# A change to a kernel

A Trainium2 kernel in raw Bass for eight cores. Each change is traced through the code before it is run; then its result is given, and at the end why.

## The inputs

The reference program's inputs, by name, type and shape, before any split over the cores:

~~~text
L0_attn_hidden_states: float32 [1, 2048, 128]
L0_attn_Wq: float32 [128, 128]
L0_attn_bq: float32 [128]
L0_attn_Wk: float32 [128, 128]
L0_attn_bk: float32 [128]
L0_attn_Wv: float32 [128, 128]
L0_attn_bv: float32 [128]
L0_attn_Wo: float32 [128, 128]
L0_attn_bo: float32 [128]
L0_attn_rel_W: float32 [3, 256]
L0_attn_rel_b: float32 [3]
L0_attn_logical_bias: float32 [16, 3]
L0_attn_gate_W: float32 [16, 128]
L0_attn_gate_b: float32 [16]
L0_ffn_Wr1: float32 [128, 64]
L0_ffn_br1: float32 [64]
L0_ffn_ln_scale: float32 [64]
L0_ffn_ln_bias: float32 [64]
L0_ffn_Wr2: float32 [64, 8]
L0_ffn_br2: float32 [8]
L0_ffn_W1: float32 [8, 128, 1024]
L0_ffn_b1: float32 [8, 1024]
L0_ffn_W2: float32 [8, 512, 128]
L0_ffn_b2: float32 [8, 128]
~~~

## The kernel

This version passes the check below. Parts that the changes do not touch are left out, as marked.

~~~python
from contextlib import ExitStack
from dataclasses import dataclass
import concourse.bass as bass
from concourse import mybir
F32 = mybir.dt.float32
F16 = mybir.dt.float16
I32 = mybir.dt.int32
ALU = mybir.AluOpType
ACT = mybir.ActivationFunctionType
AX_X = mybir.AxisListType.X
P = 128
NCORES = 8
S, D = 2048, 128
H, HD = 16, 8
T = S // P
OWN = S // NCORES
QT = OWN // P
NS = 512
FC = S // NS
CT = NS // P
GROUPS, SIDES, GH = 4, 2, 2
SIDE = P // SIDES
# ... lines 23 to 26 left out
UQ = P // GH
UNITS = OWN // UQ
STEPS = UNITS * T
PAIRS = GROUPS * FC
MAXS = SIDES * PAIRS
HPS = H // SIDES
IB = 8
WHOLE_ROWS, ROWS = 4 * IB, 6 * IB
BLOCKS = P // IB // SIDES
HALVES = 2
CW = S // HALVES
JC = CW // P
# ... lines 39 to 42 left out
E, F = 8, 512
FT = F // P
# ... lines 45 to 62 left out
def build(nc, x, consts, w1, w2, out):
    a_dram = nc.dram_tensor("a_parts", [2, OWN, 4, H], F16, kind="Internal").ap()
    p_dram = nc.dram_tensor("p_parts", [QT * HALVES, P, 4, CW], F16, kind="Internal").ap()
# ... lines 66 to 137 left out
def layer(nc, sb, sem, g):
# ... lines 139 to 141 left out
    p_dram, a_dram, w1, w2, out = g["p_dram"], g["a_dram"], g["w1"], g["w2"], g["out"]
    with ExitStack() as ctx:
# ... lines 144 to 167 left out
        gtop = sb("gtop", [P, UNITS, HPS], F32, ctx)
        gparts = sb("gparts", [P, 2, QT, 2, 2, H], F16, ctx)
        ast = sb("ast", [P, QT * BLOCKS, H], F16, ctx)
        diag = sb("diag", [P, IB], F16, ctx)
        acur = sb("acur", [P, QT, BLOCKS * H, IB], F16, ctx)
        ex = sb("ex", [P, QT, 2, 2, NS], F32, ctx)
        prob = sb("prob", [P, QT, HALVES, 2, CW], F32, ctx)
        pp = sb("pp", [P, 2, 4, CW], F16, ctx)
        pst = sb("pst", [P, 2, BLOCKS, CW], F16, ctx)
        pst2 = ex[:, :, :, :, :].rearrange("p t a e n -> p (t a e n)").bitcast(F16).rearrange("p (b k) -> p b k", b=BLOCKS)
        stacks = {(0, 0): pst[:, 0], (0, 1): pst[:, 1], (1, 0): pst2, (1, 1): pst[:, 0]}
        kh = pst[:, 1, 0:2, :].rearrange("p a n -> p (a n)")
        kl = pst[:, 1, 2:4, :].rearrange("p a n -> p (a n)")
        mx = sb("mx", [P, MAXS], F32, ctx)
# ... lines 182 to 186 left out
        xn2 = sb("xn2", [P, QT, D], F32, ctx)
# ... lines 188 to 193 left out
        lgt = sb("lgt", [P, QT, E], F32, ctx)
        pairs = sb("pairs", [P, E, E], F32, ctx)
        same = sb("same", [P, E, E], F32, ctx)
        chosen = sb("chosen", [P, QT, E], F32, ctx)
        row = sb("row", [P, QT], F32, ctx)
        apart = sb("apart", [P, QT, E], F32, ctx)
        wts = sb("wts", [P, QT, E], F32, ctx)
        down_wts = sb("down_wts", [P, QT, E], F32, ctx)
        wtT = sb("wtT", [E, QT, P], F32, ctx)
        b1s = sb("b1s", [P, E, 2 * FT], F32, ctx)
        G = sb("G", [P, PACE, P], F32, ctx)
        hid = sb("hid", [P, 2, FT, P], F32, ctx)
        w1p = prob[:, :, :, :, :].rearrange("p t c r k -> p (t c r k)").bitcast(F16).rearrange(
            "p (e a n) -> p e a n", e=E, a=2)
        w2s = pst[:, 1].rearrange("p b k -> p (b k)").bitcast(F32).rearrange("p (e n d) -> p e n d", e=E, n=FT)
        w1raw = [xs[:, T - 2 * F // D:, :].rearrange("p t d -> p (t d)"), xT[:, S - 2 * F:]]
        names = ["first", "later", "bn", "rs", "xn", "xn_act", "tr", "xt", "kc", "kh", "kl", "units", "w_small", "w_q",
                 "w_nat", "w_rel", "q_ps", "qum", "qud", "qb", "nat_ps", "nat", "turn", "gexp", "w_top", "gate", "gparts", "zero_a", "a_out", "a_in",
# ... lines 212 to 218 stand in the diff
        for c in range(FC):
            s[f"x{c}"] = sem(f"a_x{c}", ctx)
        for half in range(HALVES):
            s[f"k_in{half}"] = sem(f"a_k_in{half}", ctx)
            for w in range(P // UQ):
                for v in range(SIDES):
                    s[f"st_in{half}{w}{v}"] = sem(f"a_st_in{half}{w}{v}", ctx)
                    if half:
                        s[f"st_late{half}{w}{v}"] = sem(f"a_st_late{half}{w}{v}", ctx)
        for w in range(P // UQ):
            s[f"p_out{w}"] = sem(f"a_p_out{w}", ctx)
        for t in range(QT):
            for name in ("ag", "rs", "h", "hrs", "hg", "r", "w"):
                s[f"{name}{t}"] = sem(f"e_{name}{t}", ctx)
# ... lines 233 to 238 stand in the diff
        OWN_QUERIES = (1, 2)
        NATURAL = 3
        BUSY_BANKS = (7, 3)
# ... lines 242 to 244 left out
        HIDDEN = QT * E * FT
# ... lines 246 to 248 left out
        def cols(c):
            return slice(c * NS, (c + 1) * NS)
        def unit(n):
            return divmod(n, P // UQ)
        def relation_sums(t, c):
            half, at = divmod(c, FC // HALVES)
            return prob[:, t, half, :, at * NS:(at + 1) * NS]
        def hidden(n):
            rest, ft = divmod(n, FT)
            t, e = divmod(rest, E)
            return t, e, ft, rest
        WHOLE = slice(0, CW)
        QUARTERS = (slice(0, NS), slice(NS, CW))
        def place(t, c, cols=None):
            return 2 * (0 if (t, c) == (0, 0) else 3 + c if t == 1 else 1 + QUARTERS.index(cols))
        max_banks = (psM[:, 0, :], psM[:, 1, :], psX[:, :])
        def half_of(t, c):
            return t * HALVES + c
        def parts_of(t, c):
            return pp[:, half_of(t, c) % 2].rearrange("p (r n) k -> p r n k", n=2)
        with nc.Block() as block:
            @block.sync
            def _(sp):
                xv = x_view(g["x"])
                for c in range(FC):
                    sp.dma_start(xs[:, CT * c:CT * (c + 1), :], xv[:, CT * c:CT * (c + 1), :]).then_inc(s[f"x{c}"], 16)
                sp.dma_start(cst[:, N_FIRST:], g["consts"][:, N_FIRST:]).then_inc(s["later"], 16)
                def stack_keys(half):
                    sp.wait_ge(s["kl"], 2 * (half + 1))
                    here = slice(half * CW, (half + 1) * CW)
                    for first, part in ((0, kh), (LOW_QUERIES, kh), (LOW_KEYS, kl)):
# ... lines 280 to 316 stand in the diff
                for z in range(2):
                    sp.dma_start(a_dram[z].rearrange("(t p) a h -> p t (a h)", p=P),
                                 gparts[:, z].rearrange("p t r n h -> p t (r n h)")).then_inc(s["a_out"], 16)
                stack_keys(1)
                sp.wait_ge(s["a_out"], 16 * 2)
                sp.wait_ge(s["zero_a"], 1)
                for z in range(2):
                    first, last = ((0, WHOLE_ROWS), (WHOLE_ROWS, ROWS))[z]
                    from_queries = a_dram[z][:, 0:4:1 + z].rearrange("(b v i) a h -> v (i a) b h", v=SIDES, i=IB)
                    for v in range(SIDES):
                        sp.dma_start(ast[v * SIDE + first:v * SIDE + last, :, :], from_queries[v]).then_inc(s["a_in"], 16)
                def load_w1(e):
                    if e == 0:
                        sp.wait_ge(s["xn"], FC * ON_DVE)
                        sp.wait_ge(s["xn_act"], FC * (CT - ON_DVE))
                    elif e == 1:
                        sp.wait_ge(s["kc"], FC)
                        sp.wait_ge(s["v_ps"], FC)
                        sp.wait_ge(s["b_ps"], 3 * FC)
# ... lines 336 to 356 stand in the diff
                sp.wait_ge(s["out"], 16 * QT)
            @block.gpsimd
            def _(pool):
# ... lines 360 to 390 left out
                def diagonal(n):
                    t, w = unit(n)
                    blocks = slice(n * UB, (n + 1) * UB)
                    rows = slice(w * UB * H, (w + 1) * UB * H)
                    nc.gpsimd.tensor_tensor(
                        acur[:, t, rows, :],
                        ast[:, blocks, :].rearrange("p b (h a) -> p (b h) a", a=1).to_broadcast([P, UB * H, IB]),
                        diag[:, :].rearrange("p (a i) -> p a i", a=1).to_broadcast([P, UB * H, IB]),
                        ALU.mult).then_inc(s["acur"], 1)
                def sums(t, c):
                    pool.wait_ge(s["ex"], EXPS * c + 4 * (t + 1))
                    a, added = relation_sums(t, c), s[("add_last", "add1")[t]]
                    nc.gpsimd.tensor_tensor(a, a, ex[:, t, c % 2, :, :], ALU.add).then_inc(added, 1)
                    if t == 1:
                        pool.wait_ge(added, c + 1)
                        nc.gpsimd.tensor_scalar(a, a, CAP, 0.0, ALU.min, ALU.max).then_inc(s["sum1"], 1)
                def lows(t, c, first=0, classes=2, cols=WHOLE):
                    end = first + classes
                    pool.wait_ge(s["hi"], place(t, c, cols) + end)
                    a = parts_of(t, c)
# ... lines 411 to 418 stand in the diff
                def queries(n):
                    full = [P, GROUPS, GH, UQ]
                    mine = qud[:, :, n * UQ:(n + 1) * UQ]
                    nc.gpsimd.tensor_tensor(qb[:, n], mine.rearrange("p g (a i) -> p g a i", a=1).to_broadcast(full),
                                            zm[:, :].rearrange("p (a z b) -> p a z b", a=1, b=1).to_broadcast(full),
                                            ALU.mult).then_inc(s["qb"], 1)
                pool.wait_ge(s["qud"], GROUPS)
                queries(0)
# ... lines 427 to 431 left out
                nc.gpsimd.tensor_tensor(gtop[:, :, :], gate2, dL[:, 2:3, H:].to_broadcast([P, UNITS, HPS]),
# ... lines 433 to 438 left out
                    twice = gated[:, t, :, :].rearrange("p r (a h) -> p r a h", a=1).to_broadcast([P, 2, 2, H])
                    pool.wait_ge(s["gparts"], t + 1)
                    nc.gpsimd.tensor_tensor(gparts[:, 1, t], twice, gparts[:, 0, t], ALU.subtract).then_inc(s["gparts"], 1)
# ... lines 442 to 462 stand in the diff
                b1 = C("b1").rearrange("p (e n) -> p e n", e=E)
                nc.gpsimd.tensor_copy(b1s[:, :, FT:], b1[:, :, FT:]).then_inc(s["b1_sc"], 1)
# ... lines 465 to 471 stand in the diff
                    pool.wait_ge(s["w_hi"], e + 1)
                    nc.gpsimd.tensor_tensor(w1p[:, e, 1, :], raw, w1p[:, e, 0, :], ALU.subtract).then_inc(s["w_lo"], 1)
                pool.wait_ge(s["lo"], place(1, 0))
                highs(1, 0)
                lows(1, 0)
                for e in range(2):
                    split_w1(e)
                highs(1, 1)
                lows(1, 1)
                pool.wait_ge(s["lo"], place(1, 1) + 2)
                for e in range(2, E):
                    split_w1(e)
                for roots in ("rs1", "hrs1"):
                    improve_root_beside(nc, pool, s[roots], g, QT - 1)
            @block.scalar
            def _(act):
                act.dma_start(cst[:, 0:N_FIRST], g["consts"][:, 0:N_FIRST]).then_inc(s["first"], 16)
                act.preload_act_table_set("natural_log_exp_and_others")
                def root(c):
                    rough_root(nc, act, s["rs"], g, slice(CT * c, CT * (c + 1)), ROOT_STEPS * c)
# ... lines 492 to 496 left out
                def tokens(c):
                    act.wait_ge(s["tr"], c + 1)
                    nc.scalar.copy(xT[:, cols(c)], banks[TRANSPOSED[c % 2]]).then_inc(s["xt"], 1)
                def high_keys(c):
                    act.wait_ge(s["kc"], c + 1)
                    nc.scalar.activation(kh[:, cols(c)], banks[KEYS[c]], ACT.Identity, bias=C("bkC")).then_inc(s["kh"], 1)
# ... lines 503 to 518 left out
                def logarithm(t, c, r, cols=WHOLE):
                    act.wait_ge(s[f"sum{t}"], c * FC // HALVES + cols.stop // NS)
                    a = prob[:, t, c, r, cols]
                    nc.scalar.activation(a, a, ACT.Ln, bias=1.0).then_inc(s["ln"], 1)
                def probability(t, c, r, cols=WHOLE):
                    act.wait_ge(s["ln"], place(t, c, cols) + r + 1)
                    a = prob[:, t, c, r, cols]
                    nc.scalar.activation(a, a, ACT.Exp, scale=-1.0).then_inc(s["prob"], 1)
                def highs(t, c, r, cols):
                    act.wait_ge(s["prob"], place(t, c, cols) + r + 1)
                    nc.scalar.copy(parts_of(t, c)[:, r, 0, cols], prob[:, t, c, r, cols]).then_inc(s["hi"], 1)
                def probabilities(t, c, cols=WHOLE):
                    for step in (logarithm, probability, highs):
                        for r in range(2):
                            step(t, c, r, cols)
# ... lines 534 to 564 left out
                probabilities(0, 0)
# ... lines 566 to 570 left out
                def top_columns(n):
# ... lines 572 to 574 left out
                    for z in range(GH):
                        half = slice(z * UQ, (z + 1) * UQ)
                        nc.scalar.activation(
                            shpad[half, :, :].rearrange("p g (v r) -> p g v r", v=SIDES)[:, :, :, SHIFT_ROW + GH + z],
                            gtop[half, n, :].rearrange("p (g v) -> p g v", v=SIDES), ACT.Copy,
                            scale=-1.0).then_inc(s["sh_top"], 1)
                def shift_rows(n):
                    act.wait_ge(s["sh_ps"], n + 1)
                    act.wait_ge(s["qb"], n + 1)
                    row = SIDE + SHIFT_ROW
                    nc.scalar.activation(qb[row:row + SHIFT_ROWS, n].rearrange("p g z i -> p (g z i)"),
                                         psX[row:row + SHIFT_ROWS, :], ACT.Copy,
                                         scale=1.0 / SHIFT_UNIT).then_inc(s["shrow"], 1)
                top_columns(0)
                relation_exps(3, 0)
# ... lines 590 to 596 stand in the diff
                        act.wait_ge(s["av"], k - 1)
                    nc.scalar.activation(ET[:, k % 2, :], psS[:, k % 2, :], ACT.Exp).then_inc(s["exps"], 1)
                def copy_outputs(n):
                    act.wait_ge(s["av"], T * (n + 1))
# ... lines 601 to 603 left out
                def copy_transposed(n):
# ... lines 605 to 608 left out
                    nc.scalar.copy(attT[:, :, w * UQ:(w + 1) * UQ],
                                   psX[0:VP * HD, 2 * P:3 * P].rearrange("p (z i) -> p z i", z=GH)).then_inc(s["aT"], 1)
                def copy_tokens(t):
                    act.wait_ge(s["xt2_ps"], t + 1)
                    nc.scalar.copy(xT2[:, t, :], banks[ROUTE[t]][:, 0:P]).then_inc(s["xt2"], 1)
                    act.wait_ge(s["xt2"], t + 1)
                    nc.scalar.copy(xp[:, 0, t, :], xT2[:, t, :]).then_inc(s["x_hi"], 1)
                def column_root(roots):
                    rough_root(nc, act, s[roots], g, slice(0, 1))
# ... lines 618 to 631 left out
                def gelu(n):
                    t, e, ft, _ = hidden(n)
                    act.wait_ge(s["x2ps"], n + 1)
                    if n == 0:
                        act.wait_ge(s["b1_sc"], 2)
                    if n >= PACE:
                        act.wait_ge(s["hd"], n - PACE + 1)
                    nc.scalar.activation(G[:, n % PACE, :], banks[X2_BANKS[n % PACE]][:, 0:P], ACT.Gelu_apprx_tanh,
# ... lines 640 to 647 stand in the diff
                               ROUTE_AT["router_statistics"] + 1: (column_root, "hrs0")})
                for k in range(STEPS):
                    n, j = divmod(k, T)
                    exps(k)
                    if n > 0 and j == 0:
# ... lines 653 to 665 stand in the diff
                          LAST_AT["router_gelu"]: router_gelu, LAST_AT["copy_hidden"]: copy_hidden,
                          LAST_AT["sigmoid"]: sigmoid}
                for n in range(HIDDEN):
                    gelu(n)
                    if n in beside:
                        beside[n](UNITS - 1 if n == LAST_AT["copy_transposed"] else QT - 1)
            @block.vector
            def _(dve):
                def statistics(c):
# ... lines 675 to 684 left out
                    return slice(CT * c, CT * (c + 1))
                def normalize(c):
                    tiles = slice(CT * c, CT * (c + 1))
# ... lines 688 to 693 left out
                def root(c):
                    newton_root(nc, dve, s["rs"], g, slice(CT * c, CT * (c + 1)), ROOT_STEPS * c)
                def low_keys(c):
                    dve.wait_ge(s["kh"], c + 1)
                    nc.vector.scalar_tensor_tensor(kl[:, cols(c)], banks[KEYS[c]], C("bkC"), kh[:, cols(c)], ALU.add,
# ... lines 699 to 701 left out
                for c in range(FC):
                    if c + 1 < FC:
# ... lines 704 to 708 left out
                    if c + 1 < FC:
# ... lines 710 to 735 left out
                def sums(c):
                    dve.wait_ge(s["ex"], EXPS * c + 4)
                    a = relation_sums(0, c)
                    nc.vector.tensor_tensor(a, a, ex[:, 0, c % 2, :, :], ALU.add).then_inc(s["add0"], 1)
                    dve.wait_ge(s["add0"], c + 1)
                    nc.vector.tensor_scalar(a, a, CAP, None, ALU.min).then_inc(s["sum0"], 1)
                def cap(c):
                    dve.wait_ge(s["add_last"], c - FC // HALVES + 1)
                    a = relation_sums(0, c)
                    nc.vector.tensor_scalar(a, a, CAP, None, ALU.min).then_inc(s["sum0"], 1)
                def maxima(lo, hi):
                    for m in range(lo, min(hi, MAXS)):
                        dve.wait_ge(s["mxs"], m + 1)
                        nc.vector.reduce_max(mx[:, m:m + 1], psM[:, m % 2, :], AX_X).then_inc(s["mxused"], 1)
# ... lines 750 to 754 left out
                def shift(n):
                    dve.wait_ge(s["mxused"], MAXS * (n + 1))
# ... lines 757 to 759 left out
                    for z in range(GH):
                        half = slice(z * UQ, (z + 1) * UQ)
# ... lines 762 to 771 left out
                def normalize(n):
# ... lines 773 to 778 left out
                    for z in range(GH):
                        half = slice(z * UQ, (z + 1) * UQ)
                        nc.vector.tensor_tensor(att[half, :, :].rearrange("p (a r) d -> p a r d", a=VP // VG),
                                                v[half, :, :, z * HD:(z + 1) * HD],
                                                den[half, :, :].rearrange("p a (r b) -> p a r b", b=1)
                                                .to_broadcast([UQ, VP // VG, VG, HD]), ALU.mult).then_inc(s["att"], 1)
# ... lines 785 to 803 left out
                def normalize_tokens(t):
                    dve.wait_ge(s[f"rs{t}"], ROOTED_STEPS[t])
                    nc.vector.tensor_scalar(xn2[:, t, :], xs[:, t, :], mv[:, t, 0:1], rstd[:, t:t + 1],
                                            ALU.subtract, ALU.mult).then_inc(s["xn2"], 1)
                def low_tokens(t):
                    dve.wait_ge(s["x_hi"], t + 1)
                    nc.vector.tensor_tensor(xp[:, 1, t, :], xT2[:, t, :], xp[:, 0, t, :], ALU.subtract).then_inc(s["x_lo"], 1)
                def router_statistics(t):
                    dve.wait_ge(s["h_ps"], t + 1)
# ... lines 813 to 817 left out
                    dve.wait_ge(s["xn2"], t + 1)
# ... lines 819 to 851 left out
                def rank(t):
# ... lines 853 to 856 left out
                    nc.vector.tensor_tensor(l, banks[ROUTE[t]][:, 3 * P:3 * P + E], C("br2"), ALU.add).then_inc(done, 1)
                    dve.wait_ge(done, 1)
                    mine = l.rearrange("p (e a) -> p e a", a=1).to_broadcast([P, E, E])
                    other = l.rearrange("p (a e) -> p a e", a=1).to_broadcast([P, E, E])
                    nc.vector.tensor_tensor(pairs[:, :, :], other, mine, ALU.is_gt).then_inc(done, 1)
                    nc.vector.tensor_tensor(same[:, :, :], other, mine, ALU.is_equal).then_inc(done, 1)
# ... lines 863 to 866 left out
                    nc.vector.tensor_tensor(flat(same), flat(same), C("before"), ALU.mult).then_inc(done, 1)
# ... lines 868 to 877 left out
                def compare(t):
# ... lines 879 to 882 left out
                    nc.vector.scalar_tensor_tensor(apart[:, t, :], l, 2.0, row[:, t:t + 1].to_broadcast([P, E]), ALU.mult,
# ... lines 884 to 897 left out
                def copy_weights(t):
                    dve.wait_ge(s["wT_ps"], t + 1)
                    nc.vector.tensor_copy(wtT[:, t, :], banks[ROUTE[t]][0:E, 0:P]).then_inc(s["wT"], 1)
# ... lines 901 to 905 left out
                def gated_hidden(n):
                    t, e, ft, to = hidden(n)
                    dve.wait_ge(s["x1ps"], n + 1)
                    dve.wait_ge(s["gl"], n + 1)
                    if ft == 0 and to >= 2:
                        dve.wait_ge(s["yps"], to - 1)
                    nc.vector.scalar_tensor_tensor(hid[:, to % 2, ft, :], banks[X1_BANKS[n % PACE]][:, 0:P],
                                                   b1s[:, e, ft:ft + 1], G[:, n % PACE, :], ALU.add,
                                                   ALU.mult).then_inc(s["hd"], 1)
                def gather(to):
                    t, e = divmod(to, E)
# ... lines 917 to 921 left out
                    else:
                        dve.wait_ge(s["acc"], to)
                    nc.vector.scalar_tensor_tensor(xs[:, t, :], banks[SUM_BANK][:, 0:P], down_wts[:, t, e:e + 1], xs[:, t, :],
# ... lines 925 to 932 stand in the diff
                maxima(CAP_AT[0], CAP_AT[1])
                cap(3)
                maxima(CAP_AT[1], MAXS)
                shift(0)
                shift_rows(0)
                dve.wait_ge(s["v"], FC)
                nc.vector.memset(psO[:, :], 0.0).then_inc(s["zero_o"], 1)
                for k in range(STEPS):
                    n, j = divmod(k, T)
                    if n + 1 < UNITS and j == SHIFT_AT:
# ... lines 943 to 945 left out
                    if n + 1 < UNITS and j == SHIFT_AT:
# ... lines 947 to 978 left out
                beside = {LAST_AT["residual"]: residual, LAST_AT["token_statistics"]: token_statistics,
# ... lines 980 to 985 left out
                for n in range(HIDDEN):
                    t, e, ft, to = hidden(n)
# ... lines 988 to 996 left out
            def _(pe):
# ... lines 998 to 1009 left out
                def keys(c):
                    pe.wait_ge(s["xt"], c + 1)
                    nc.tensor.matmul(banks[KEYS[c]], C("wkC"), xT[:, cols(c)], start=True, stop=True).then_inc(s["kc"], 1)
# ... lines 1013 to 1028 left out
                def logits(c, r):
                    row = 3 * c + r
                    if row in OWN_QUERIES:
                        pe.wait_ge(s["qud"], 2 * OWN_QUERIES.index(row) + 2)
                    if row == NATURAL:
                        pe.wait_ge(s["nat"], 3)
                    if row >= 4:
                        before = divmod(row - 4, 3)
                        pe.wait_ge(s["ex"], EXPS * before[0] + ROW_FREE[before[1]])
                    nc.tensor.matmul(banks[row % 4], dJb[:, r, :], xT[:, cols(c)], start=True, stop=True).then_inc(s["b_ps"], 1)
# ... lines 1039 to 1047 left out
                def max_product(n, m, out):
                    c, gr, v = max_of(m)
                    side = slice(v * SIDE, (v + 1) * SIDE)
                    nc.tensor.matmul(out, qb[side, n, gr].rearrange("p z i -> p (z i)"), kst[side, gr, cols(c)],
                                     start=True, stop=True).then_inc(s["mxs"], 1)
                def maxima(lo, hi):
                    for m in range(lo, hi):
                        if m == 0:
                            pe.wait_ge(s["qb"], 1)
                        if m >= 2:
                            pe.wait_ge(s["mxused"], m - 1)
                        max_product(0, m, psM[:, m % 2, :])
# ... lines 1060 to 1064 left out
                def keep_busy(bank, times, width=NS):
                    for _ in range(times):
                        nc.tensor.matmul(banks[bank][:, 0:width], kst[:, 0, 0:P], kst[:, 0, 0:width], start=True, stop=True)
# ... lines 1068 to 1078 left out
                def bias(k, block, v, own):
                    n, j = divmod(k, T)
                    t, w = unit(n)
                    c, jj = divmod(j, JC)
                    rows = v if own else 1 - v
                    side, b, at = slice(rows * SIDE, rows * SIDE + ROWS), w * UB + block, (SIDES * block + rows) * IB
                    return nc.tensor.matmul(score_bank(k, v).rearrange("p (h i) -> p h i", h=HPS)[:, :, at:at + IB],
                                            stacks[t, c][side, b, jj * P:(jj + 1) * P],
                                            acur[side, t, b * H + HPS * v:b * H + HPS * (v + 1), :],
                                            start=own and block == 0, stop=not own and block == UB - 1,
                                            skip_group_check=True)
                def bias_waits(k):
                    n, j = divmod(k, T)
                    t, w = unit(n)
                    c, jj = divmod(j, JC)
                    if j == 0:
                        pe.wait_ge(s["acur"], n + 2)
# ... lines 1096 to 1102 stand in the diff
                        pe.wait_ge(s["ex"], EXPS * FC)
                    if k >= 2:
                        pe.wait_ge(s["exps"], k - 1)
                def own_biases(k):
                    bias_waits(k)
                    for block in range(UB):
                        for v in range(SIDES):
                            bias(k, block, v, True)
                def other_biases(k):
                    pe.wait_ge(s["own"], SIDES * (k + 1))
                    for block in range(UB):
                        for v in range(SIDES):
                            ins = bias(k, block, v, False)
                    ins.then_inc(s["scores"], 1)
                def product(k, gr, v):
                    n, j = divmod(k, T)
                    side = slice(v * SIDE, (v + 1) * SIDE)
# ... lines 1120 to 1124 left out
                def shift_ready(k):
                    n, j = divmod(k, T)
# ... lines 1127 to 1133 left out
                def scores_beside_maxima(k, one, other):
# ... lines 1135 to 1137 left out
                    for block in range(UB):
# ... lines 1139 to 1142 left out
                    for block in range(UB):
# ... lines 1144 to 1178 left out
                def transpose_tokens(t):
                    pe.wait_ge(s["xn2"], t + 1)
                    if t == 0:
                        pe.wait_ge(s["mxused"], MAXS * UNITS)
                    nc.tensor.transpose(banks[ROUTE[t]][:, 0:P], xn2[:, t, :], C("ident")).then_inc(s["xt2_ps"], 1)
                def router_hidden(t):
                    pe.wait_ge(s["xt2"], t + 1)
                    nc.tensor.matmul(banks[ROUTE[t]][:, P:P + R1], xT2[:, t, :], C("wr1"), start=True, stop=True).then_inc(s["h_ps"], 1)
# ... lines 1187 to 1189 left out
                def router_logits(t):
                    pe.wait_ge(s["hT"], t + 1)
                    nc.tensor.matmul(banks[ROUTE[t]][:, 3 * P:3 * P + E], hT[:, t, :], C("wr2")[0:R1, :],
                                     start=True, stop=True).then_inc(s["l_ps"], 1)
                def transpose_weights(t):
                    pe.wait_ge(s[f"w{t}"], 1)
                    nc.tensor.transpose(banks[ROUTE[t]][0:E, 0:P], wts[:, t, :], C("ident")).then_inc(s["wT_ps"], 1)
                def weighted_b2(t):
                    pe.wait_ge(s["wT"], t + 1)
                    nc.tensor.matmul(banks[ROUTE[t]][:, 2 * P:3 * P], wtT[:, t, :], C("b2")[0:E, :],
                                     start=True, stop=True).then_inc(s["b2_ps"], 1)
                def up(n):
                    t, e, ft, _ = hidden(n)
                    if e == 0 and ft == 0:
                        pe.wait_ge(s["x_lo"], t + 1)
                    if t == 0 and ft == 0:
                        pe.wait_ge(s["w_lo"], e + 1)
                    if n < 2:
                        pe.wait_ge(s["exps"], STEPS - 1 + n)
                    if n == 2:
                        pe.wait_ge(s["osb"], UNITS)
                    for half, done, used, bank in ((1, "x2ps", "gl", X2_BANKS[n % PACE]), (0, "x1ps", "hd", X1_BANKS[n % PACE])):
                        if n >= PACE:
                            pe.wait_ge(s[used], n - PACE + 1)
                        here = slice(half * F + ft * P, half * F + (ft + 1) * P)
                        for k, (wpart, xpart) in enumerate(((0, 0), (0, 1), (1, 0))):
                            ins = nc.tensor.matmul(banks[bank][:, 0:P], w1p[:, e, wpart, here], xp[:, xpart, t, :],
                                                   start=k == 0, stop=k == 2)
                        ins.then_inc(s[done], 1)
# ... lines 1219 to 1226 stand in the diff
                    ins = nc.tensor.matmul(banks[SUM_BANK][:, 0:P], hid[:, to % 2, ft, :], w2s[:, e, ft, :],
                                           start=ft == 0, stop=ft == FT - 1)
                    if ft == FT - 1:
# ... lines 1230 to 1237 left out
                pe.wait_ge(s["w_rel"], 3)
                for r in range(3):
                    logits(0, r)
# ... lines 1241 to 1277 stand in the diff
                keep_busy(BUSY_BANKS[1], WARM[1])
                shift_transpose(0)
                keep_busy(BUSY_BANKS[1], WARM[2])
                for k in range(2):
                    own_biases(k)
                beside = {ROUTE_AT["transpose_tokens"]: transpose_tokens, ROUTE_AT["router_hidden"]: router_hidden,
                          ROUTE_AT["transpose_hidden"]: transpose_hidden, ROUTE_AT["router_logits"]: router_logits}
                for k in range(STEPS):
                    n, j = divmod(k, T)
# ... lines 1287 to 1312 left out
                    if n + 1 < UNITS and j == SHIFT_AT:
                        shift_transpose(n + 1)
                    if k in beside:
                        beside[k](0)
# ... lines 1317 to 1324 left out
                beside = {LAST_AT["out_transpose"]: out_transpose, LAST_AT["out_project"]: out_project,
# ... lines 1326 to 1328 left out
                for n in range(2, HIDDEN):
                    t, e, ft, to = hidden(n)
# ... lines 1331 to 1334 left out
                    if n in beside:
                        beside[n](UNITS - 1 if n == LAST_AT["out_transpose"] else QT - 1)
                for part in range(FT):
                    down(QT * E - 1, part)
# ... lines 1339 to 1355 left out
def maxima_jobs():
    at, done, used = [[] for _ in range(STEPS)], MAXS, [MAXS - 1, MAXS, 0]
    for n in range(1, UNITS):
        begin = 0 if n == 1 else T * (n - 2) + SHIFT_AT
# ... lines 1360 to 1372 left out
ROUTE_AT = {"token_statistics": 39, "token_root": 41, "normalize_tokens": 46, "transpose_tokens": 49, "copy_tokens": 49,
# ... lines 1374 to 1376 left out
LAST_AT = {"normalize": 1, "out_transpose": 4, "copy_transposed": 4, "out_project": 5, "residual": 5, "token_statistics": 6,
           "token_root": 7, "normalize_tokens": 13, "transpose_tokens": 15, "copy_tokens": 15, "low_tokens": 16,
           "router_hidden": 17, "router_statistics": 17, "router_variance": 18, "router_root": 19, "normalize_router": 25,
# ... lines 1380 to 1386 stand in the diff
_NAMES = ["attn_Wq", "attn_bq", "attn_Wk", "attn_bk", "attn_Wv", "attn_bv", "attn_Wo", "attn_bo", "attn_rel_W",
          "attn_rel_b", "attn_logical_bias", "attn_gate_W", "attn_gate_b", "ffn_Wr1", "ffn_br1", "ffn_ln_scale",
          "ffn_ln_bias", "ffn_Wr2", "ffn_br2", "ffn_b1", "ffn_b2"]
def kernel(**inputs):
# ... lines 1391 to 1397 left out
    put("wvT", g["attn_Wv"].T)
    def by_tile(a):
        return a.reshape(SIDES, GROUPS, GH, HD, -1)
    put("wkC", by_tile(g["attn_Wk"]).transpose(0, 2, 3, 1, 4).reshape(D, D).T)
    put("bkC", by_tile(g["attn_bk"]).transpose(0, 2, 3, 1, 4).reshape(D, 1))
    wo = g["attn_Wo"].T.reshape(VP, GH, HD, D).transpose(0, 2, 1, 3)
# ... lines 1404 to 1407 left out
    put("gateT", np.concatenate([g["attn_gate_W"], gate_w]).T)
    put("relI", g["attn_rel_W"][:, :D].T)
    put("relJ", g["attn_rel_W"][:, D:].T)
# ... lines 1411 to 1417 left out
    put("wqS", wq_rows.reshape(GROUPS * P, D).T)
    put("bqS", bq_rows.reshape(GROUPS, P).T)
# ... lines 1420 to 1423 left out
    put("gateb2", np.repeat(by_side(g["attn_gate_b"]).reshape(GH, HPS), UQ, axis=0))
    bias = g["attn_logical_bias"]
    sides = np.repeat(by_side(bias).reshape(GH, HPS, 3).transpose(0, 2, 1), UQ, axis=0)
    put("bias", np.concatenate([np.broadcast_to(bias.T, (P, 3, H)), sides], 2).reshape(P, -1))
    bv = g["attn_bv"].reshape(VP, GH, HD).transpose(1, 0, 2)
    put("bv", np.repeat(bv.reshape(GH, VP * HD), UQ, axis=0))
# ... lines 1430 to 1453 left out
~~~

## The check

Each version is built for the chip and then run in the instruction-level simulator with its race detector on. The run must end, and the outputs must be finite and agree with the reference within bounds. A version can fail by a data race, a semaphore race, a deadlock, NaN or inf, wrong values, a read of memory that it has not written, or a refusal by the build. The simulator fills memory that was never written with NaN and refuses most reads of bytes that still belong to an earlier tile.

## Change 1, to the kernel above

~~~diff
--- before.py
+++ after.py
@@ -212,7 +212,7 @@
                  "v_ps", "v", "v_ones", "b_ps", "ex", "add0", "add1", "add_last", "sum0", "sum1", "ln", "prob", "hi", "lo",
                  "acur", "mxs", "mxused", "zero_sh", "sh", "sh_top", "sh_ps", "shrow", "zero_o", "own", "scores",
                  "exps", "av", "osb", "o_ps", "den", "att", "attb", "aT_ps", "aT", "y_ps", "bo", "y", "st",
-                 "w1_in0", "w1_in1", "w2_in", "w_sc", "w_hi", "w_lo", "b1_sc", "xn2", "xt2_ps", "xt2", "x_hi", "x_lo", "h_ps",
+                 "w1_in00", "w1_in01", "w1_in10", "w1_in11", "w2_in", "w_sc", "w_hi", "w_lo", "b1_sc", "xn2", "xt2_ps", "xt2", "x_hi", "x_lo", "h_ps",
                  "gelu_exp", "hT_ps", "hT", "l_ps", "sig", "wd", "wT_ps", "wT", "b2_ps", "b2_in", "x2ps", "x1ps", "gl", "hd",
                  "yps", "acc", "out"]
         s = {name: sem("a_" + name, ctx) for name in names}
@@ -233,6 +233,7 @@
         K_INS = 16 * 3 * SIDES
         UB = UQ // IB // SIDES
         ST_INS = 16 * 2
+        W2_PIECES = 4
         QSCALE = float(HD) ** -0.5
         TRANSPOSED = VALUES = (7, 4)
         KEYS = (5, 6, 7, 4)
@@ -280,37 +281,29 @@
                         for v in range(SIDES):
                             sp.dma_start(kst[v * SIDE + first:v * SIDE + first + PIECE, :, here],
                                          part[v * SIDE:(v + 1) * SIDE, here]).then_inc(s[f"k_in{half}"], 16)
-                def stack_probabilities(t, c, cols=WHOLE, landed="st_in"):
-                    k, made = half_of(t, c), place(t, c, cols) + 2
+                def parts_made(t, c, cols=WHOLE):
+                    made = place(t, c, cols) + 2
                     sp.wait_ge(s["hi"], made)
                     sp.wait_ge(s["lo"], made)
-                    if (t, c) == (0, 1):
-                        for half in range(HALVES):
-                            sp.wait_ge(s[f"k_in{half}"], K_INS)
-                    if (t, c) == (1, 0):
-                        sp.wait_ge(s["sum0"], FC)
-                        sp.wait_ge(s["sum1"], FC)
-                    if (t, c) == (1, 1):
-                        sp.wait_ge(s["scores"], T + JC)
-                    for w in range(P // UQ):
-                        mine = slice(w * UQ, (w + 1) * UQ)
-                        sp.dma_start(p_dram[k, mine, :, cols], pp[mine, k % 2, :, cols]).then_inc(s[f"p_out{w}"], 16)
-                    for w in range(P // UQ):
-                        mine = slice(w * UQ, (w + 1) * UQ)
-                        whole = p_dram[k, mine, :, cols].rearrange("(b v i) a n -> v (i a) b n", v=SIDES, i=IB)
-                        high = p_dram[k, mine, 0:4:2, cols].rearrange("(b v i) r n -> v (i r) b n", v=SIDES, i=IB)
-                        sp.wait_ge(s[f"p_out{w}"], 8 * made)
-                        for v in range(SIDES):
-                            if w > 0:
-                                sp.wait_ge(s[f"{landed}{c}{w - 1}{v}"], ST_INS * (t + 1))
-                            sp.dma_start(stacks[t, c][v * SIDE:v * SIDE + WHOLE_ROWS, w * UB:(w + 1) * UB, cols],
-                                         whole[v]).then_inc(s[f"{landed}{c}{w}{v}"], 16)
-                        for v in range(SIDES):
-                            sp.wait_ge(s[f"{landed}{c}{w}{v}"], ST_INS * t + 16)
-                            sp.dma_start(stacks[t, c][v * SIDE + WHOLE_ROWS:v * SIDE + ROWS, w * UB:(w + 1) * UB, cols],
-                                         high[v]).then_inc(s[f"{landed}{c}{w}{v}"], 16)
+                def write_parts(t, c, w, cols=WHOLE):
+                    k, mine = half_of(t, c), slice(w * UQ, (w + 1) * UQ)
+                    sp.dma_start(p_dram[k, mine, :, cols], pp[mine, k % 2, :, cols]).then_inc(s[f"p_out{w}"], 16)
+                def read_stack(t, c, w, written, cols=WHOLE, landed="st_in"):
+                    k, mine = half_of(t, c), slice(w * UQ, (w + 1) * UQ)
+                    whole = p_dram[k, mine, :, cols].rearrange("(b v i) a n -> v (i a) b n", v=SIDES, i=IB)
+                    high = p_dram[k, mine, 0:4:2, cols].rearrange("(b v i) r n -> v (i r) b n", v=SIDES, i=IB)
+                    blocks = slice(w * UB, (w + 1) * UB)
+                    sp.wait_ge(s[f"p_out{w}"], 16 * written)
                     for v in range(SIDES):
-                        sp.wait_ge(s[f"{landed}{c}{P // UQ - 1}{v}"], ST_INS * (t + 1))
+                        sp.dma_start(stacks[t, c][v * SIDE:v * SIDE + WHOLE_ROWS, blocks, cols],
+                                     whole[v]).then_inc(s[f"{landed}{c}{w}{v}"], 16)
+                    for v in range(SIDES):
+                        sp.wait_ge(s[f"{landed}{c}{w}{v}"], ST_INS * t + 16)
+                        sp.dma_start(stacks[t, c][v * SIDE + WHOLE_ROWS:v * SIDE + ROWS, blocks, cols],
+                                     high[v]).then_inc(s[f"{landed}{c}{w}{v}"], 16)
+                def stack_landed(t, c, w, landed="st_in"):
+                    for v in range(SIDES):
+                        sp.wait_ge(s[f"{landed}{c}{w}{v}"], ST_INS * (t + 1))
                 sp.wait_ge(s["units"], 1)
                 stack_keys(0)
                 sp.wait_ge(s["gparts"], 2 * QT)
@@ -336,21 +329,67 @@
                     else:
                         sp.wait_ge(s["w_lo"], e - 1)
                     for half in range(2):
-                        if half:
-                            sp.wait_ge(s[f"w1_in{e % 2}"], 16 * (2 * (e // 2) + 1))
                         here = slice(half * F, (half + 1) * F)
-                        sp.dma_start(w1raw[e % 2][:, here], w1[e, :, here]).then_inc(s[f"w1_in{e % 2}"], 16)
-                stack_probabilities(0, 0)
-                for cols, landed in zip(QUARTERS, ("st_in", "st_late")):
-                    stack_probabilities(0, 1, cols, landed)
+                        sp.dma_start(w1raw[e % 2][:, here], w1[e, :, here]).then_inc(s[f"w1_in{e % 2}{half}"], 16)
+                    sp.wait_ge(s[f"w1_in{e % 2}0"], 16 * (e // 2 + 1))
+                def load_w2(i):
+                    if i == 0:
+                        sp.wait_ge(s["scores"], 2 * T)
+                    else:
+                        sp.wait_ge(s["w2_in"], 16 * i)
+                    some = slice(i * E // W2_PIECES, (i + 1) * E // W2_PIECES)
+                    sp.dma_start(w2s[:, some], w2[some].rearrange("e (n p) d -> p e n d", p=P)).then_inc(s["w2_in"], 16)
+                parts_made(0, 0)
+                write_parts(0, 0, 0)
+                read_stack(0, 0, 0, 1)
+                write_parts(0, 0, 1)
+                parts_made(0, 1, QUARTERS[0])
+                for half in range(HALVES):
+                    sp.wait_ge(s[f"k_in{half}"], K_INS)
+                stack_landed(0, 0, 0)
+                write_parts(0, 1, 0, QUARTERS[0])
+                read_stack(0, 1, 0, 2, QUARTERS[0])
+                stack_landed(0, 1, 0)
+                read_stack(0, 0, 1, 1)
+                parts_made(0, 1, QUARTERS[1])
+                write_parts(0, 1, 0, QUARTERS[1])
+                stack_landed(0, 0, 1)
+                read_stack(0, 1, 0, 3, QUARTERS[1], "st_late")
+                write_parts(0, 1, 1)
+                stack_landed(0, 1, 0, "st_late")
                 load_w1(0)
+                read_stack(0, 1, 1, 2)
+                stack_landed(0, 1, 1)
+                parts_made(1, 0)
+                write_parts(1, 0, 0)
+                sp.wait_ge(s["sum0"], FC)
+                sp.wait_ge(s["sum1"], FC)
+                read_stack(1, 0, 0, 4)
+                write_parts(1, 0, 1)
+                stack_landed(1, 0, 0)
+                parts_made(1, 1)
+                write_parts(1, 1, 0)
+                sp.wait_ge(s["scores"], JC)
+                read_stack(1, 1, 0, 5)
+                sp.wait_ge(s["p_out1"], 16 * 3)
+                write_parts(1, 1, 1)
+                stack_landed(1, 1, 0)
                 load_w1(1)
-                for c in range(HALVES):
-                    stack_probabilities(1, c)
-                for e in range(2, E):
-                    load_w1(e)
-                sp.wait_ge(s["scores"], 2 * T)
-                sp.dma_start(w2s, w2.rearrange("e (n p) d -> p e n d", p=P)).then_inc(s["w2_in"], 16)
+                read_stack(1, 0, 1, 4)
+                stack_landed(1, 0, 1)
+                load_w1(2)
+                load_w1(3)
+                sp.wait_ge(s["scores"], T + JC)
+                read_stack(1, 1, 1, 4)
+                stack_landed(1, 1, 1)
+                load_w1(4)
+                load_w1(5)
+                load_w2(0)
+                load_w1(6)
+                load_w2(1)
+                load_w1(7)
+                load_w2(2)
+                load_w2(3)
                 for t in range(QT):
                     sp.wait_ge(s["acc"], E * (t + 1))
                     sp.dma_start(out[t * P:(t + 1) * P, :], xs[:, t, :]).then_inc(s["out"], 16)
@@ -411,8 +450,8 @@
                     nc.gpsimd.tensor_tensor(a[:, first:end, 1, cols], prob[:, t, c, first:end, cols], a[:, first:end, 0, cols],
                                             ALU.subtract).then_inc(s["lo"], classes)
                 def highs(t, c):
-                    for w in range(P // UQ):
-                        pool.wait_ge(s[f"p_out{w}"], 16 * (1 + 2 * c))
+                    for w, written in ((0, (1, 3)), (1, (1, 2))):
+                        pool.wait_ge(s[f"p_out{w}"], 16 * written[c])
                     for r in range(2):
                         pool.wait_ge(s["prob"], place(t, c) + r + 1)
                         nc.gpsimd.tensor_copy(parts_of(t, c)[:, r, 0, :], prob[:, t, c, r, :]).then_inc(s["hi"], 1)
@@ -442,21 +481,23 @@
                 sums(1, 0)
                 sums(1, 1)
                 lows(0, 0)
+                sums(0, 2)
                 pool.wait_ge(s["a_in"], 16 * 2 * SIDES)
                 pool.wait_ge(s["acur"], 1)
                 diagonal(0)
-                sums(0, 2)
                 queries(1)
                 sums(0, 3)
-                for cols in QUARTERS:
-                    for r in range(2):
-                        lows(0, 1, r, 1, cols)
+                for r in range(2):
+                    lows(0, 1, r, 1, QUARTERS[0])
                 sums(1, 2)
                 sums(1, 3)
                 diagonal(1)
-                for n in range(2, UNITS):
-                    queries(n)
-                    diagonal(n)
+                queries(2)
+                for r in range(2):
+                    lows(0, 1, r, 1, QUARTERS[1])
+                diagonal(2)
+                queries(3)
+                diagonal(3)
                 nc.gpsimd.tensor_tensor(xs[:, 0:QT, :], xs[:, 0:QT, :],
                                         C("bo").rearrange("p (a d) -> p a d", a=1).to_broadcast([P, QT, D]),
                                         ALU.add).then_inc(s["bo"], 1)
@@ -465,7 +506,8 @@
                 nc.gpsimd.tensor_scalar(b1s[:, :, 0:FT], b1[:, :, 0:FT], WSCALE, 1.0, ALU.mult, ALU.mult).then_inc(s["b1_sc"], 1)
                 def split_w1(e):
                     raw = w1raw[e % 2]
-                    pool.wait_ge(s[f"w1_in{e % 2}"], 32 * (e // 2 + 1))
+                    for half in range(2):
+                        pool.wait_ge(s[f"w1_in{e % 2}{half}"], 16 * (e // 2 + 1))
                     nc.gpsimd.tensor_scalar(raw, raw, WSCALE, 1.0, ALU.mult, ALU.mult).then_inc(s["w_sc"], 1)
                     pool.wait_ge(s["w_sc"], e + 1)
                     nc.gpsimd.tensor_copy(w1p[:, e, 0, :], raw).then_inc(s["w_hi"], 1)
@@ -590,7 +632,6 @@
                 probabilities(0, 1, QUARTERS[0])
                 values(3)
                 relation_exps(3, 1)
-                probabilities(0, 1, QUARTERS[1])
                 def exps(k):
                     act.wait_ge(s["scores"], k + 1)
                     if k >= 2:
@@ -640,8 +681,9 @@
                                          bias=b1s[:, e, FT + ft:FT + ft + 1], scale=1.0 / WSCALE).then_inc(s["gl"], 1)
                 shift_rows(0)
                 top_columns(1)
-                pieces = [(step, 1, c, r) for c in range(HALVES) for step in (logarithm, probability) for r in range(2)]
-                beside = dict(zip((2, 4, 6, 8, 10, 12, 14, 17), pieces))
+                pieces = [(step, 0, 1, r, QUARTERS[1]) for step in (logarithm, probability, highs) for r in range(2)]
+                pieces += [(step, 1, c, r) for c in range(HALVES) for step in (logarithm, probability) for r in range(2)]
+                beside = dict(zip((0, 1, 2, 3, 4, 5, 7, 8, 10, 11, 13, 15, 17, 19), pieces))
                 beside.update({ROUTE_AT["copy_tokens"]: (copy_tokens, 0), ROUTE_AT["router_gelu"]: (router_gelu, 0),
                                ROUTE_AT["copy_hidden"]: (copy_hidden, 0), ROUTE_AT["sigmoid"]: (sigmoid, 0),
                                ROUTE_AT["token_statistics"] + 1: (column_root, "rs0"),
@@ -653,13 +695,13 @@
                         copy_outputs(n - 1)
                     if n > 0 and j == OUT_TRANSPOSE_AT - 1:
                         copy_transposed(n - 1)
-                    if k in beside:
-                        step, *which = beside[k]
-                        step(*which)
                     if j == SHIFT_AT and n + 1 < UNITS:
                         shift_rows(n + 1)
                         if n + 2 < UNITS:
                             top_columns(n + 2)
+                    if k in beside:
+                        step, *which = beside[k]
+                        step(*which)
                 act.preload_act_table_set("gelu_apprx_tanh_and_others")
                 copy_outputs(UNITS - 1)
                 beside = {LAST_AT["copy_transposed"]: copy_transposed, LAST_AT["copy_tokens"]: copy_tokens,
@@ -925,8 +967,8 @@
                                                    ALU.mult, ALU.add).then_inc(s["acc"], 1)
                 sums(0)
                 low_keys(2)
+                maxima(0, 2)
                 low_keys(3)
-                maxima(0, 2)
                 sums(1)
                 maxima(2, CAP_AT[0])
                 cap(2)
@@ -1096,7 +1138,7 @@
                     if jj == 0:
                         for v in range(SIDES):
                             pe.wait_ge(s[f"st_in{c}{w}{v}"], ST_INS * (t + 1))
-                    if t == 0 and c == 1 and jj == JC // 2:
+                    if n == 0 and c == 1 and jj == JC // 2:
                         for v in range(SIDES):
                             pe.wait_ge(s[f"st_late{c}{w}{v}"], ST_INS)
                     if k == 0:
@@ -1219,8 +1261,9 @@
                 def down(to, ft):
                     t, e = divmod(to, E)
                     pe.wait_ge(s["hd"], FT * to + ft + 1)
+                    if t == 0 and e % (E // W2_PIECES) == 0 and ft == 0:
+                        pe.wait_ge(s["w2_in"], 16 * (e * W2_PIECES // E + 1))
                     if to == 0 and ft == 0:
-                        pe.wait_ge(s["w2_in"], 16)
                         pe.wait_ge(s["b2_in"], 1)
                     if to > 0 and ft == 0:
                         pe.wait_ge(s["acc"], to)
@@ -1241,37 +1284,40 @@
                 tokens(3)
                 keys(2)
                 keys(3)
-                for r in range(3):
-                    logits(1, r)
+                logits(1, 0)
                 pe.wait_ge(s["kl"], 2)
                 pe.wait_ge(s["k_in0"], K_INS)
-                maxima(0, 4)
+                maxima(0, 2)
+                logits(1, 1)
+                logits(1, 2)
+                maxima(2, 4)
                 logits(2, 0)
+                maxima(4, 6)
+                logits(2, 1)
+                maxima(6, 8)
                 pe.wait_ge(s["later"], 16)
                 values(0)
-                maxima(4, 8)
+                maxima(8, 10)
+                logits(2, 2)
+                maxima(10, 13)
                 values(1)
-                maxima(8, 10)
-                logits(2, 1)
-                maxima(10, 12)
-                logits(2, 2)
-                maxima(12, 14)
+                maxima(13, 16)
                 logits(3, 0)
-                maxima(14, 16)
+                pe.wait_ge(s["k_in1"], K_INS)
+                maxima(16, 19)
                 values(2)
-                pe.wait_ge(s["k_in1"], K_INS)
-                maxima(16, 18)
+                maxima(19, 22)
                 logits(3, 1)
-                maxima(18, 20)
+                maxima(22, 25)
                 logits(3, 2)
-                maxima(20, 22)
+                maxima(25, 28)
                 values(3)
                 pe.wait_ge(s["v"], FC - 1)
                 keep_busy(BUSY_BANKS[0], WARM[3])
-                for m in range(22, MAXS):
+                for m in range(28, MAXS):
                     maxima(m, m + 1)
                     if m < MAXS - 1:
-                        keep_busy(BUSY_BANKS[0], WARM[0] + 4 * (m == CAP_AT[1] + 1))
+                        keep_busy(BUSY_BANKS[0], WARM[0])
                 pe.wait_ge(s["v"], FC)
                 pe.wait_ge(s["v_ones"], 1)
                 pe.wait_ge(s["ex"], EXPS * FC)
@@ -1380,7 +1426,7 @@
            "router_gelu": 27, "transpose_hidden": 29, "copy_hidden": 29, "router_logits": 31, "rank": 31, "count": 32,
            "choose": 33, "compare": 34, "sigmoid": 36, "weigh": 37, "transpose_weights": 40, "copy_weights": 40,
            "weighted_b2": 43, "add_b2": 43}
-CAP_AT = (18, 26)
+CAP_AT = (24, 29)
 WARM = (1, 3, 4, 0)
 B2_BEFORE = (LAST_AT["add_b2"] - 2) // FT
 DOWN_AT = ((), (0, 1), (2, 3), ())
~~~

### Trace

1. Hunks in order.
 - Names: `w1_in0/1` become `w1_in00, 01, 10, 11`.
 - `W2_PIECES = 4`.
 - SP helpers: `stack_probabilities` is split into `parts_made`, `write_parts`, `read_stack` and `stack_landed` (`pp`, `p_dram`, `pst`, `ex`, semaphores `p_out*`, `st_in*`, `st_late*`).
 - SP program: the order is rewritten per unit; `load_w1(e)` is interleaved with the stacks.
 - Pool `highs`: the `p_out` counts change.
 - Pool order: `sums(0, 2)` is earlier, and `lows` of `QUARTERS[1]` comes after `queries(2)`.
 - `split_w1`: two waits, one per half.
 - ACT: the second quarter of (0, 1) moves into the step loop, pieces get new steps, and `beside` runs after `shift_rows`.
 - DVE: `low_keys(3)` and `maxima(0, 2)` are swapped.
 - PE: the late wait is taken only for `n == 0`, `w2_in` is waited for in four parts, and logits, maxima and values are reordered.
 - `CAP_AT = (24, 29)`.

2. Constants. UQ = 64, UNITS = 4, T = 16, JC = 8, UB = 4, STEPS = 64. `place` gives 0 for (0,0), 2 and 4 for the quarters of (0,1), 6 for (1,0), 8 for (1,1). So `parts_made` waits for 2, 4, 6, 8, 10 on both `hi` and `lo`.

3. `p_out` counts. p_out0 rises at (0,0), Q0, Q1, (1,0), (1,1): 16, 32, 48, 64, 80. The reads of w = 0 pass written = 1, 2, 3, 4, 5, which match. p_out1 rises at (0,0), (0,1) whole, (1,0), (1,1): 16, 32, 48, 64. The reads of w = 1 pass 1, 2, 4, 4. Could two writes in flight share p_out1? `sp.wait_ge(s["p_out1"], 16 * 3)` stands before `write_parts(1, 1, 1)`, and the earlier writes are each awaited by a read before the next is issued. The Trainium skill's DMA page warns that two DMAs in flight on one semaphore can fill each other's count; here none do. Pool `highs(1,0)` waits for 16 and 16, and `highs(1,1)` for 48 and 32, which are the reads of each `pp` half. Closed.

4. Stack semaphores. st_in00 goes 16, 32 (t = 0), then 48, 64 (t = 1). The waits are `ST_INS * t + 16` and `ST_INS * (t + 1)`, and each t = 1 use follows a `stack_landed` at t = 0. st_late10 reaches 32. For n = 1 the whole width arrives through st_in11, so restricting the late wait to `n == 0` is right. Closed.

5. Stack memory. `stacks[1, 1]` is `pst[:, 0]`. Blocks 0:4 are read in steps 0 to 7, and the reload waits `scores >= 8`. Blocks 4:8 are read in steps 16 to 23, and the reload waits for `T + JC` = 24. `stacks[1, 0]` is `ex`, guarded by `sum0` and `sum1 >= 4`. `stacks[0, 1]` lies over `kh` and `kl`, guarded by both `k_in` waits. `w2s` lies on `pst[:, 1]`, guarded by `scores >= 32`. Closed.

6. ACT loop. Fourteen pieces meet fourteen step numbers. (0,1) Q1: logarithms at k = 0, 1, probabilities at 2, 3, highs at 4, 5. Then (1,0): logarithms at 7, 8 and probabilities at 10, 11; (1,1): logarithms at 13, 15 and probabilities at 17, 19. So `prob` reaches 8 at k = 11 and 10 at k = 19. Do steps 0 to 5 need Q1 of the stack? `jj == JC // 2` with c = 1 is first met at step 12, and with own biases up to two steps ahead that is asked no earlier than step 10. Q1 highs are out at k = 5. Nothing circular here.

7. Pool order. `diagonal` and `queries` keep ascending n, so `acur` and `qb` mean the same. `lows` of Q1 waits `hi` 5 and 6, supplied at k = 4, 5; `queries(2)` and `diagonal(1)` are already issued. Closed.

8. W1 loading counts. `split_w1(e)` waits both halves at `16 * (e // 2 + 1)`. `load_w1(e)` issues both, and e >= 2 waits `w_lo >= e - 1`, so raw buffer e % 2 is free. The counts agree. The remaining matter is where SP issues each load relative to Pool.

9. Does SP issue `load_w1(1)` before Pool needs it? The tail of Pool is untouched by the diff: `highs(1, 0)`, `lows(1, 0)`, `for e in range(2): split_w1(e)`, then `highs(1, 1)`, `lows(1, 1)`. With e = 1, `split_w1` waits `w1_in10 >= 16` and `w1_in11 >= 16`. Their only first increments come from `load_w1(1)`.

 SP after the change: `load_w1(0)`, `read_stack(0, 1, 1, 2)`, `parts_made(1, 0)`, `write_parts(1, 0, 0)`, `read_stack(1, 0, 0, 4)`, `write_parts(1, 0, 1)`, `stack_landed(1, 0, 0)`, `parts_made(1, 1)`, and only after more work `load_w1(1)`.

10. Values at that point. `parts_made(1, 1)` waits `hi >= 10` and `lo >= 10`. After Pool's `highs(1, 0)` and `lows(1, 0)` both stand at 8. Could another engine raise `hi` to 10? ACT's `highs` runs for (0,0), Q0 and Q1 only, 2 + 2 + 2 = 6; the new pieces for t = 1 hold only `logarithm` and `probability`. `hi` 9 and 10 come from Pool's `highs(1, 1)`, and `lo` 9 and 10 from Pool's `lows(1, 1)`, both behind `split_w1(1)` in Pool's program.

 So SP waits for Pool's `hi` = 10; Pool waits for w1_in10 = 16; that DMA is behind SP's wait. The old order ran `load_w1(1)` before `stack_probabilities(1, c)`, so the cycle is new. `split_w1(0)` completes, since `load_w1(0)` is already issued.

11. Is the point reached? `parts_made(1, 0)` needs `prob` 7 and 8 from k = 10, 11. PE needs the stacks of unit 0, loaded before `load_w1(0)`, and `diagonal(0)`. The printed waits let this through. If anything stopped earlier by a wait, it would also be a hang.

12. Remaining hunks. DVE `maxima(0, 2)` before `low_keys(3)`: PE issues m = 0, 1 after only `kl >= 2` and `k_in0`, so this order does not block. `logits(1, 1)` and `logits(1, 2)` precede m = 2, so `sums(1)` can be fed. `cap(2)` at 24 needs `logits(2, 2)`, issued before m = 10. `cap(3)` at 29 needs `logits(3, 2)`, issued before m = 25. The bank waits inside `values` are left out, so nothing is claimed about them. `down` waits w2_in at 16, 32, 48, 64 for e = 0, 2, 4, 6, and `load_w2` serialises its pieces. Closed.

13. Weighing. The counts, stack reuse and maxima order hold as printed. The cycle between SP's `parts_made(1, 1)` and Pool's `split_w1(1)` does not depend on timing and is met on every schedule. The forecast is that SP and Pool block each other for ever; PE later also stalls for want of the stacks of t = 1.

Verdict before the run: it deadlocks (chance of passing: 2 in 100).

### Result

The version deadlocked.

~~~text
DeadlockException: Deadlock detected!
simulate(): machine quiescent with 17 timeline(s) still parked — deadlock:
  core 0 I-1532: parked on SemWait { wait: SyncWait { sync_type: semaphore, id: 145, ant_name: Some("a_mxs"), wait_mode: sem_ge_imm, wait_value: Some(118), wait_reg: None }, receive_overhead_ns: 7 }
  core 0 I-160: parked on SemWait { wait: SyncWait { sync_type: semaphore, id: 142, ant_name: Some("a_hi"), wait_mode: sem_ge_imm, wait_value: Some(10), wait_reg: None }, receive_overhead_ns: 0 }
  core 0 I-336: parked on SemWait { wait: SyncWait { sync_type: semaphore, id: 170, ant_name: Some("a_w1_in10"), wait_mode: sem_ge_imm, wait_value: Some(16), wait_reg: None }, receive_overhead_ns: 8 }
[cut]
~~~

## Trying a fix

Step 10 found this fault. `a_hi` 10 is the wait of `parts_made(1, 1)` on SP; `a_w1_in10` 16 is Pool's in `split_w1(1)`. `load_w1(1)` must be issued before SP's wait. `a_mxs` 118 likely is starved DVE; the message is cut.

~~~diff
--- before.py
+++ after.py
@@ -368,4 +368,5 @@
                 write_parts(1, 0, 1)
                 stack_landed(1, 0, 0)
+                load_w1(1)
                 parts_made(1, 1)
                 write_parts(1, 1, 0)
@@ -375,5 +376,4 @@
                 write_parts(1, 1, 1)
                 stack_landed(1, 1, 0)
-                load_w1(1)
                 read_stack(1, 0, 1, 4)
                 stack_landed(1, 0, 1)
~~~

`load_w1(1)` waits only for `kc`, `v_ps` and `b_ps`, which PE raises before its step loop, so Pool can finish `split_w1(1)` and raise `hi` and `lo` to 10. `load_w1(2)` and `load_w1(3)` then find `w_lo` 1 and 2. No count changes, and the buffer `w1raw[1]` keeps its guards. The risk is a race or stall later in the reordered program, in left-out lines, that the deadlock hid. Chance of passing: 85 in 100.

The patched version passed the check.

The run confirms that issuing `load_w1(1)` ahead of `parts_made(1, 1)` cures the circular wait; the patched version was not run on a chip. It gives up placing the writes of (1, 1) ahead of that load. Running `split_w1(1)` after `lows(1, 1)` would also break this cycle, so "must" is too strong. "waits only for" is false: `load_w1(1)` ends with a wait for `w1_in10` at 16.

## Why change 1 failed

The rule is program order on each queue plus semaphore counts, from the code and the message. Before the change SP issued `load_w1(1)` ahead of `stack_probabilities(1, c)`, so Pool's unchanged order was safe. A chip would hang too (not run), since the Trainium skill's page on debugging hangs names unsatisfiable semaphore waits as a cause.

The trace in hindsight. The forecast was right. Steps 9 and 10 decided it.

One phrase in step 13 is too wide: "for want of the stacks of t = 1". SP passes `stack_landed(1, 0, 0)` before `parts_made(1, 1)`, so blocks 0:4 of (1, 0) have landed. What is missing is the other three loads.

Step 12 is also wrong that PE issues m = 0 and 1 "after only `kl >= 2` and `k_in0`": `maxima` on PE first waits for `qb` at 1 when m is 0. That wait takes no part in the cycle.

Step 12 left the bank waits inside `values` open because those lines are left out. Step 6 partly assumed how far ahead own biases run. The patched version keeps both orders, so the simulator finds no deadlock there. Step 11's claim that the point is reached is confirmed.

To carry over. When a change moves a DMA issue later on one queue, list the waits now ahead of it and check that no engine raising those counts first waits, in its own program order, for that same DMA, directly or through the waits of other engines.
